# A change to a kernel

A Trainium2 kernel in Tile for eight cores. Each change is traced through the code before it is run; then its result is given, and at the end why.

## The inputs

From the reference program:

~~~python
kernel_name = 'mk_decoder_postln_d1_seqx_r8_2a934d'
~~~

The reference program's inputs, by name, type and shape, before any split over the cores:

~~~text
x: bfloat16 [2, 256, 512]
ctx_4096: bfloat16 [2, 512, 512]
L0_attn_Wq: bfloat16 [512, 512]
L0_attn_bq: bfloat16 [512]
L0_attn_Wk: bfloat16 [512, 512]
L0_attn_bk: bfloat16 [512]
L0_attn_Wv: bfloat16 [512, 512]
L0_attn_bv: bfloat16 [512]
L0_attn_Wo: bfloat16 [512, 512]
L0_attn_bo: bfloat16 [512]
L0_xattn_Wq_w: bfloat16 [512, 512]
L0_xattn_Wq_b: bfloat16 [512]
L0_xattn_Wk_w: bfloat16 [512, 512]
L0_xattn_Wk_b: bfloat16 [512]
L0_xattn_fn_w: bfloat16 [512]
L0_xattn_qn_w: bfloat16 [512]
L0_xattn_kn_w: bfloat16 [512]
L0_ffn_w_gate: bfloat16 [256, 512]
L0_ffn_s_wgate: bfloat16 [256]
L0_ffn_w_up: bfloat16 [256, 512]
L0_ffn_s_wup: bfloat16 [256]
L0_ffn_w_down: bfloat16 [512, 256]
L0_ffn_s_wdown: bfloat16 [512]
L0_ffn_inv_gate: bfloat16 [512]
L0_ffn_inv_up: bfloat16 [512]
L0_ffn_inv_inter: bfloat16 [256]
~~~

## The kernel

This version passes the check below.

~~~python
from concourse import mybir, bass, dve_ops
from concourse.libnrt import PhysicalAddress, logical_to_physical_core_id, get_dma_mask_from_physical
from concourse.kernels.custom_comms.operand import DstId, remote_transfer
ACT = mybir.ActivationFunctionType
OP = mybir.AluOpType
AX = mybir.AxisListType
BF = mybir.dt.bfloat16
F32 = mybir.dt.float32
H = mybir.dt.float16
G4 = ("core_b", "hbm")
THR = 64.0 ** 2
POOL = [mybir.EngineType.Pool]
def input_shard_spec():
    a = ("core_a",)
    return {
        "x": (a, None, None),
        "ctx_4096": (a, None, None),
        "L0_attn_Wq": (G4, None), "L0_attn_bq": (G4,),
        "L0_attn_Wk": (G4, None), "L0_attn_bk": (G4,),
        "L0_attn_Wv": (G4, None), "L0_attn_bv": (G4,),
    }
def kernel(tc, ins, outs):
    nc = tc.nc
    i = {k.replace("L0_", ""): v for k, v in ins.items()}
    with tc.sbuf_pool(name="sb", bufs=1) as sb, tc.psum_pool(name="ps", bufs=7) as ps, tc.manual_schedule():
        body(tc, nc, i, outs[0], sb, ps)
def body(tc, nc, i, out, sb, ps):
    PE, V, A, P, S = nc.tensor, nc.vector, nc.scalar, nc.gpsimd, nc.sync
    def T(shape, dt, name):
        return sb.tile(shape, dt, name=name)
    def bank(shape, dt, name):
        return ps.tile(shape, dt, name=name, tag="bank")
    def mm(o, l, r, a=False, z=False, pos=None):
        kw = {} if pos is None else {"tile_position": pos}
        PE.matmul(o, lhsT=l, rhs=r, start=a, stop=z, skip_group_check=True, **kw)
    def load(eng, name, shape, src, dt=BF):
        t = T(shape, dt, name)
        eng.dma_start(out=t[:], in_=src)
        return t
    def row(k):
        return i[k][:].unsqueeze(0)
    def tiles(k, n=128):
        return i[k].rearrange("(k p) d -> p k d", p=n)
    xt = T([128, 2, 512], BF, "xt")
    xv = i["x"][0].rearrange("(k p) d -> p k d", p=128)
    S.dma_start(out=xt[:, 0, :], in_=xv[:, 0, :])
    A.dma_start(out=xt[:, 1, :], in_=xv[:, 1, :])
    wq = load(S, "wq", [128, 512], i["attn_Wq"][:, :])
    A.preload_act_table_set("natural_log_exp_and_others")
    g = A.partition_id() % 4
    wk = load(S, "wk", [128, 512], i["attn_Wk"][:, :])
    wv = load(S, "wv", [128, 512], i["attn_Wv"][:, :])
    fnB = load(S, "fnB", [128, 512], row("xattn_fn_w").to_broadcast([128, 512]))
    co = load(A, "co", [128, 512], i["ctx_4096"][0][bass.ds(g * 128, 128), :])
    wk2 = load(S, "wk2", [128, 4, 512], tiles("xattn_Wk_w"))
    bkB = load(S, "bkB", [128, 512], row("xattn_Wk_b").to_broadcast([128, 512]))
    gs = S.partition_id() % 4
    xob = T([65, 512], BF, "xob")
    S.dma_start(out=xob[0:64, :], in_=i["x"][0][bass.ds(gs * 64, 64), :])
    S.dma_start(out=xob[64:65, :], in_=row("attn_bo"))
    wo = load(S, "wo", [128, 4, 512], tiles("attn_Wo"))
    wq2 = load(S, "wq2", [128, 4, 512], tiles("xattn_Wq_w"))
    bqr = load(S, "bqr", [1, 512], row("xattn_Wq_b"))
    cx = load(S, "cx", [128, 4, 512], i["ctx_4096"][0].rearrange("(k p) d -> p k d", p=128))
    wg = T([128, 2, 512], BF, "wg")
    wu = T([128, 2, 512], BF, "wu")
    wd = T([128, 4, 256], BF, "wd")
    invB = T([128, 2, 256], BF, "invB")
    swB = T([128, 2, 128], BF, "swB")
    iiB = T([128, 128], BF, "iiB")
    def late_loads():
        S.dma_start(out=wd[:], in_=tiles("ffn_w_down"))
        S.dma_start(out=wg[:], in_=tiles("ffn_w_gate"))
        S.dma_start(out=wu[:], in_=tiles("ffn_w_up"))
        for h in range(2):
            hs = slice(64 * h, 64 * h + 64)
            for n, k in enumerate(["ffn_inv_gate", "ffn_inv_up"]):
                S.dma_start(out=invB[hs, n, :], in_=row(k)[:, 256 * h:256 * h + 256].to_broadcast([64, 256]))
        for h in range(2):
            hs = slice(64 * h, 64 * h + 64)
            for n, k in enumerate(["ffn_s_wgate", "ffn_s_wup"]):
                S.dma_start(out=swB[hs, n, :], in_=row(k)[:, 128 * h:128 * h + 128].to_broadcast([64, 128]))
            S.dma_start(out=iiB[hs, :], in_=row("ffn_inv_inter")[:, 128 * h:128 * h + 128].to_broadcast([64, 128]))
    idf = T([128, 128], F32, "idf")
    P.memset(idf[:], 0.0)
    P.affine_select(out=idf[:], in_=idf[:], pattern=[[-1, 128]], compare_op=OP.not_equal, fill=1.0, base=0, channel_multiplier=1)
    cm = T([128, 128], BF, "cm")
    P.memset(cm[:], 0.0)
    P.affine_select(out=cm[:], in_=cm[:], pattern=[[1, 128]], compare_op=OP.is_ge, fill=-1e30, base=0, channel_multiplier=-1)
    bqa = load(P, "bqa", [128, 1], i["attn_bq"][:].unsqueeze(1))
    bvB = load(P, "bvB", [128, 128], row("attn_bv").to_broadcast([128, 128]))
    vr = T([16, 128], BF, "vr")
    for n, k in enumerate(["xattn_fn_w", "xattn_qn_w", "xattn_kn_w", "ffn_s_wdown"]):
        P.dma_start(out=vr[4 * n:4 * n + 4, :], in_=i[k][:].rearrange("(c p) -> c p", p=128))
    warm = T([128, 512], BF, "warm")
    V.memset(warm[:], 0.0)
    onesr = T([1, 256], BF, "onesr")
    V.memset(onesr[:], 1.0)
    idb = T([128, 128], BF, "idb")
    V.tensor_copy(out=idb[:], in_=idf[:])
    idh = T([128, 128], H, "idh")
    V.tensor_copy(out=idh[:], in_=idf[:])
    onesc = T([128, 1], H, "onesc")
    V.memset(onesc[:], 1.0)
    meanc = T([128, 1], BF, "meanc")
    V.memset(meanc[:], 1.0 / 512)
    onesp = T([128, 2, 32], H, "onesp")
    V.memset(onesp[:], 0.0)
    V.memset(onesp[:, 0, 0:16], 1.0)
    V.memset(onesp[:, 1, 16:32], 1.0)
    vpad = T([128, 2, 4, 2, 32], H, "vpad")
    V.memset(vpad[:], 0.0)
    eps6 = T([128, 1], F32, "eps6")
    V.memset(eps6[:], 1e-6)
    eps5 = T([128, 1], F32, "eps5")
    V.memset(eps5[:], 1e-5)
    rb = T([128, 1], F32, "rb")
    V.memset(rb[:], 1536.0)
    one1 = T([128, 1], F32, "one1")
    V.memset(one1[:], 1.0)
    fm = T([128, 4, 2], H, "fm")
    V.memset(fm[:], 1.0)
    hm = T([128, 2], F32, "hm")
    idj = idf[:].rearrange("p (j e) -> p j e", j=4)
    V.tensor_reduce(out=hm[:, 0:1], in_=idj[:, :, 0:16], axis=AX.XY, op=OP.add)
    V.tensor_reduce(out=hm[:, 1:2], in_=idj[:, :, 16:32], axis=AX.XY, op=OP.add)
    bonf = T([128, 8], F32, "bonf")
    V.tensor_reduce(out=bonf[:], in_=idf[:].rearrange("p (h e) -> p h e", h=8), axis=AX.X, op=OP.add)
    V.tensor_scalar(out=hm[:], in0=hm[:], scalar1=0.25, scalar2=None, op0=OP.mult)
    evA = T([128, 2, 512], BF, "evA")
    evB = T([128, 2, 512], BF, "evB")
    V.memset(evA[:].bitcast(F32), 0.0)
    V.memset(evB[:].bitcast(F32), 0.0)
    KT = T([128, 4, 512], H, "KT")
    aT = T([128, 4, 64], H, "aT")
    R4 = T([128, 4, 1], F32, "R4")
    fin = T([128, 256], BF, "fin")
    pairm = T([128, 128], F32, "pairm")
    idx = T([65, 64], BF, "idx")
    P.tensor_tensor(out=pairm[:, 0:64], in0=idf[:, 0:64], in1=idf[:, 64:128], op=OP.add)
    P.tensor_scalar(out=pairm[:, 0:64], in0=pairm[:, 0:64], scalar1=1.0 / 512, scalar2=None, op0=OP.mult)
    P.tensor_copy(out=pairm[:, 64:128], in_=pairm[:, 0:64])
    P.tensor_copy(out=idx[0:64, :], in_=idf[0:64, 0:64])
    P.memset(idx[64:65, :], 1.0)
    cof = T([128, 512], BF, "cof")
    P.tensor_tensor(out=cof[:], in0=co[:], in1=fnB[:], op=OP.mult)
    with tc.collective(replica_groups=[list(range(8))], shared_outs=[KT[:], aT[:], R4[:], evA[:], evB[:]], sems=5) as cc:
        swap = T([128, 128], F32, "swap")
        swapb = T([128, 128], BF, "swapb")
        bones = T([128, 8], BF, "bones")
        busyb = ps.tile([128, 512], F32, name="busyb", bufs=1)
        def busy(n, cols=512):
            for _ in range(n):
                mm(busyb[:, 0:cols], warm[:, 0:128], warm[:, 0:cols], True, True)
        def trb(srcs, dt=BF):
            p = srcs[0].shape[0]
            t = bank([128, len(srcs), p], dt, "tr")
            for c, b in enumerate(srcs):
                PE.transpose(out=t[:, c, :], in_=b, identity=(idb if dt == BF else idh)[0:p, 0:p])
            return t
        def cols(src):
            return [src[:, c * 128:(c + 1) * 128] for c in range(src.shape[-1] // 128)]
        def ev(e, o, src):
            (e.tensor_copy if e is V else e.copy)(out=o, in_=src)
        def wtr(dst, src, kt, c, e):
            t = trb([src[:, k, c * 128:(c + 1) * 128] for k in range(kt)])
            ev(e, dst[:, c, :], t[:].rearrange("p k q -> p (k q)"))
        def wtr2(dst, src, c, e):
            t = trb([src[:, k, (c + m) * 128:(c + m + 1) * 128] for m in range(2) for k in range(2)])
            ev(e, dst[:, c:c + 2, :], t[:].rearrange("p (m k) q -> p m (k q)", m=2))
        def mask(s):
            mm(s[:, :, 0:128], idb[:], cm[:].unsqueeze(1).to_broadcast([128, 2, 128]), True, False)
        def rstd(name, src, eps, scale=1.0):
            t = T([128, src.shape[-1]], F32, name + "_l")
            A.activation(out=t[:], in_=src, func=ACT.Ln, bias=eps[:], scale=scale)
            r = T([128, src.shape[-1]], F32, name)
            A.activation(out=r[:], in_=t[:], func=ACT.Exp, scale=-0.5)
            return r
        def sumsq(src, acc):
            V.tensor_tensor_reduce(out=junk[:], in0=src, in1=src, scale=1.0, scalar=0.0, op0=OP.mult, op1=OP.add, accum_out=acc)
        junk = T([128, 512], F32, "junk")
        junk2 = T([128, 512], F32, "junk2")
        def gather(sem, dst_of, src_of):
            for arm in tc.SwitchCoreId(POOL, n=4 * 128):
                r = arm.logical % 8
                taken, trs = 0, []
                for d in range(4):
                    peer = arm.logical - r + (r // 4) * 4 + d
                    pa_ = PhysicalAddress.from_phys(logical_to_physical_core_id(peer, arm.node_id_4, trn_type="TRN2"))
                    free = get_dma_mask_from_physical(arm.pa.phys, pa_.phys) & ~taken
                    es = [e for e in range(16) if free >> e & 1][:4]
                    assert len(es) == 4 and pa_.rid == arm.pa.rid
                    m = sum(1 << e for e in es)
                    taken |= m
                    trs.append(remote_transfer(dst_ids=[DstId(rid=pa_.rid, pnc=pa_.pnc)], dma_engine_mask=m, remote_sem=sem.sem, src=src_of(d), dst=dst_of(r % 4)))
                cc.remote_dma_fused(trs)
        def half(t, c):
            return t[:, c % 2, (c // 2) * 64:(c // 2) * 64 + 64]
        def ln_tail(name, src, nm, o):
            jk = T([128, 256], F32, name + "_j")
            ss = T([128, 1], F32, name + "_s")
            A.activation(out=jk[:], in_=src, func=ACT.Square, bias=nm[:], accum_out=ss[:])
            pp = bank([128, 1], F32, name + "_p")
            mm(pp[:], pairm[:], ss[:], True, True)
            r = rstd(name + "_r", pp[:], eps5)
            V.tensor_scalar(out=o, in0=src, scalar1=nm[:], scalar2=r[:], op0=OP.add, op1=OP.mult)
        sk, sa, sr, se0, se1 = cc.sems
        xs_ = T([65, 256], F32, "xs_")
        n = 256
        P.tensor_tensor(out=xs_[:, 0:n], in0=xob[:, 0:n], in1=xob[:, n:2 * n], op=OP.add)
        while n > 1:
            n //= 2
            P.tensor_tensor(out=xs_[:, 0:n], in0=xs_[:, 0:n], in1=xs_[:, n:2 * n], op=OP.add)
        P.tensor_scalar(out=xs_[:, 0:1], in0=xs_[:, 0:1], scalar1=-1.0 / 512, scalar2=None, op0=OP.mult)
        wqT, wkT, wvT = (T([128, 4, 128], BF, n) for n in ("wqT", "wkT", "wvT"))
        xT = T([128, 4, 256], BF, "xT")
        pT0 = T([128, 4, 2, 256], BF, "pT0")
        pT1 = T([128, 4, 2, 128], BF, "pT1")
        busy(4)
        tx0 = trb(cols(xt[:, 0, :]))
        ev(V, xT[:, :, 0:128], tx0[:])
        tx1 = trb(cols(xt[:, 1, :]))
        ev(A, xT[:, :, 128:256], tx1[:])
        tq = trb(cols(wq))
        ev(V, wqT[:], tq[:])
        bqf = T([128, 1], F32, "bqf")
        V.tensor_copy(out=bqf[:], in_=bqa[:])
        tk = trb(cols(wk))
        ev(A, wkT[:], tk[:])
        busy(1, 256)
        pq = bank([128, 256], F32, "pq")
        for c in range(4):
            mm(pq[:], wqT[:, c, :], xT[:, c, :], c == 0, c == 3)
        pk = bank([128, 256], F32, "pk")
        for c in range(4):
            mm(pk[:], wkT[:, c, :], xT[:, c, :], c == 0, c == 3)
        tv = trb(cols(wv))
        qm = T([128, 2, 256], H, "qm")
        kT = T([128, 256], H, "kT")
        V.scalar_tensor_tensor(out=qm[:], in0=pq[:].unsqueeze(1).to_broadcast([128, 2, 256]), scalar=bqf[:], in1=hm[:].unsqueeze(2).to_broadcast([128, 2, 256]), op0=OP.add, op1=OP.mult)
        ev(A, kT[:], pk[:])
        ev(V, wvT[:], tv[:])
        V.tensor_copy(out=bones[:], in_=bonf[:])
        sqk = T([128, 3, 256], BF, "sqk")
        V.tensor_tensor(out=sqk[:, 0, :], in0=kT[:], in1=kT[:], op=OP.mult)
        V.tensor_tensor(out=sqk[:, 1:3, :], in0=qm[:], in1=qm[:], op=OP.mult)
        sb0 = [bank([128, 2, 256], F32, f"s0{j}") for j in range(4)]
        for j in range(4):
            mask(sb0[j])
        for e in range(2):
            for j in range(4):
                mm(sb0[j][:, e, :], kT[32 * j:32 * j + 32, 0:128], qm[32 * j:32 * j + 32, e, :], False, True, (32 * j, 0))
        for j in range(4):
            A.activation(out=pT0[:, j], in_=sb0[j][:], func=ACT.Exp)
        wk2T = T([128, 4, 512], BF, "wk2T")
        woT = T([128, 4, 512], H, "woT")
        wq2T = T([128, 4, 512], H, "wq2T")
        coT = T([128, 4, 128], BF, "coT")
        tco = trb(cols(cof))
        pvv = bank([128, 2, 128], F32, "pvv")
        for kt in range(2):
            for c in range(4):
                mm(pvv[:, kt, :], xT[:, c, kt * 128:(kt + 1) * 128], wvT[:, c, :], kt == 0 and c == 0, c == 3)
        pv5 = pvv[:].rearrange("p k (j e d) -> p k j e d", j=4, e=2)
        bv5 = bvB[:].rearrange("p (j e d) -> p j e d", j=4, e=2)
        ev(V, coT[:], tco[:])
        pn = bank([128, 4, 8], F32, "pn")
        for kt in range(2):
            mm(pn[:, kt, :], sqk[:, 0, 128 * kt:128 * kt + 128], bones[:], kt == 0, True)
        for kt in range(2):
            for e in range(2):
                mm(pn[:, 2 + kt, :], sqk[:, 1 + e, 128 * kt:128 * kt + 128], bones[:], False, e == 1)
        nb = T([128, 2], BF, "nb")
        V.tensor_reduce(out=nb[:], in_=pn[:].rearrange("p (u k) h -> p u (k h)", u=2), axis=AX.X, op=OP.max)
        for e in range(2):
            for kt in range(2):
                V.tensor_tensor(out=vpad[:, kt, :, e, e * 16:(e + 1) * 16], in0=pv5[:, kt, :, e, :], in1=bv5[:, :, e, :], op=OP.add)
        sb1 = [bank([128, 2, 128], F32, f"s1{j}") for j in range(4)]
        ptn = bank([1, 2, 128], BF, "ptn")
        for u in range(2):
            PE.transpose(out=ptn[:, u, :], in_=nb[:, u:u + 1], identity=idb[:])
        n2 = T([1, 2], F32, "n2")
        V.tensor_reduce(out=n2[:], in_=ptn[:], axis=AX.X, op=OP.max)
        flag = T([1, 1], mybir.dt.int32, "flag")
        V.tensor_scalar(out=flag[:], in0=n2[:, 0:1], scalar1=n2[:, 1:2], scalar2=THR, op0=OP.mult, op1=OP.is_gt)
        for js in ((0, 1), (2, 3)):
            for j in js:
                mask(sb1[j])
            for e in range(2):
                for j in js:
                    mm(sb1[j][:, e, :], kT[32 * j:32 * j + 32, 128:256], qm[32 * j:32 * j + 32, e, 128:256], False, True, (32 * j, 0))
        for j in range(4):
            A.activation(out=pT1[:, j], in_=sb1[j][:], func=ACT.Exp)
        pa = bank([128, 256], F32, "pa")
        pl = bank([128, 256], F32, "pl")
        def av(kt):
            for dst, lf in ((pl, lambda j, e: onesp[:, e, :]), (pa, lambda j, e: vpad[:, kt, j, e, :])):
                for e in range(2):
                    for j in range(4):
                        mm(dst[32 * j:32 * j + 32, kt * 128:256], lf(j, e), (pT1 if kt else pT0)[:, j, e, :], kt == 0 and e == 0, e == 1, (0, 32 * j))
        av(0)
        big = nc.values_load(flag[0:1, 0:1], engines=(mybir.EngineType.PE, mybir.EngineType.DVE, mybir.EngineType.Activation), min_val=0, max_val=1, skip_runtime_bounds_check_because="a comparison's result")
        with tc.If(big > 0):
            sel = T([8, 8, 128], BF, "sel")
            V.tensor_copy(out=sel[:], in_=idf[0:8, 0:8].unsqueeze(2).to_broadcast([8, 8, 128]))
            nm = T([8, 256], BF, "nm")
            mxb = T([128, 2, 8], BF, "mxb")
            for qt in range(2):
                n = 128 * (qt + 1)
                for j in range(4):
                    pm = bank([128, 2, 256], F32, "pm")
                    mm(pm[:, :, n - 128:n], cm[:], idb[:].unsqueeze(1).to_broadcast([128, 2, 128]), True, False)
                    for e in range(2):
                        mm(pm[:, e, 0:n], qm[32 * j:32 * j + 32, e, qt * 128:(qt + 1) * 128], kT[32 * j:32 * j + 32, 0:n], False, True, (32 * j, 0))
                    V.tensor_reduce(out=mxb[:, qt, 2 * j:2 * j + 2], in_=pm[:, :, 0:n], axis=AX.X, op=OP.max, negate=True)
                pmt = bank([8, 128], BF, "pmt")
                PE.transpose(out=pmt[:], in_=mxb[:, qt, :], identity=idb[:])
                V.tensor_copy(out=nm[:, qt * 128:(qt + 1) * 128], in_=pmt[:])
            for kt in range(2):
                n = 256 - 128 * kt
                for j in range(4):
                    s = bank([128, 2, n], F32, "s")
                    mask(s)
                    for e in range(2):
                        mm(s[:, e, :], sel[:, 2 * j + e, :], nm[:, kt * 128:256], False, False)
                        mm(s[:, e, :], kT[32 * j:32 * j + 32, kt * 128:(kt + 1) * 128], qm[32 * j:32 * j + 32, e, kt * 128:256], False, True, (32 * j, 0))
                    A.activation(out=(pT1 if kt else pT0)[:, j], in_=s[:], func=ACT.Exp)
            av(0)
        so = T([128, 1], F32, "so")
        sumsq(co[:], so[:])
        av(1)
        lnl = T([128, 256], F32, "lnl")
        rl = T([128, 256], F32, "rl")
        mine = T([128, 4, 64], H, "mine")
        A.activation(out=lnl[:], in_=pl[:], func=ACT.Ln)
        A.activation(out=rl[:], in_=lnl[:], func=ACT.Exp, scale=-1.0)
        wtr(wk2T, wk2, 4, 0, V)
        V.tensor_tensor(out=mine[:].rearrange("p g t -> p (g t)"), in0=pa[:], in1=rl[:], op=OP.mult)
        for t in (wd, wg, wu, invB, swB, iiB):
            V.memset(t[0:1, 0:1], 0.0) if len(t.shape) == 2 else V.memset(t[0:1, 0, 0:1], 0.0)
        gather(sa, lambda q: aT[:, q, :], lambda d: mine[:, d, :])
        cc.wait_inc(sa, 16, acquire=[aT[:]])
        late_loads()
        wtr(wk2T, wk2, 4, 2, A)
        wtr(wk2T, wk2, 4, 1, V)
        wtr(wk2T, wk2, 4, 3, A)
        ro = rstd("ro", so[:], eps6, 1.0 / 512)
        gather(sr, lambda q: R4[:, q, :], lambda d: ro[:])
        cc.wait_inc(sr, 16, acquire=[R4[:]])
        xoc = T([65, 512], H, "xoc")
        V.tensor_scalar(out=xoc[:], in0=xob[:], scalar1=xs_[:, 0:1], scalar2=None, op0=OP.add)
        wb = bank([128, 4], F32, "wb")
        for c in range(4):
            for k in range(4):
                mm(wb[:, c:c + 1], wo[:, k, c * 128:(c + 1) * 128], meanc[:], c == 0 and k == 0, k == 3)
        wbar = T([128, 4], F32, "wbar")
        V.tensor_scalar(out=wbar[:], in0=wb[:], scalar1=-1.0, scalar2=None, op0=OP.mult)
        def wctr(dst, src, c, w, e):
            t = trb([src[:, k, c * 128:(c + 1) * 128] for k in range(4)])
            f = t[:].rearrange("p k q -> p (k q)")
            if e is V:
                V.tensor_scalar(out=dst[:, c, :], in0=f, scalar1=w, scalar2=None, op0=OP.add)
            else:
                A.activation(out=dst[:, c, :], in_=f, func=ACT.Identity, bias=w)
        wctr(woT, wo, 0, wbar[:, 0:1], V)
        k2 = T([128, 512], F32, "k2")
        sk2 = T([128, 1], F32, "sk2")
        for h in range(2):
            hs = slice(256 * h, 256 * h + 256)
            pk2 = bank([128, 256], F32, "pk2")
            for c in range(4):
                mm(pk2[:], coT[:, c, :], wk2T[:, c, hs], c == 0, c == 3)
            V.scalar_tensor_tensor(out=k2[:, hs], in0=pk2[:], scalar=ro[:], in1=bkB[:, hs], op0=OP.mult, op1=OP.add)
        wctr(woT, wo, 1, wbar[:, 1:2], A)
        sumsq(k2[:], sk2[:])
        wctr(woT, wo, 2, wbar[:, 2:3], V)
        wctr(woT, wo, 3, wbar[:, 3:4], A)
        lk = T([128, 1], F32, "lk")
        rk = T([128, 1], F32, "rk")
        l1 = T([128, 1], F32, "l1")
        r1 = T([128, 1], F32, "r1")
        A.activation(out=lk[:], in_=sk2[:], func=ACT.Ln, bias=eps6[:], scale=1.0 / 512)
        A.activation(out=rk[:], in_=lk[:], func=ACT.Exp, scale=-0.5)
        pv = trb([vr[:]])
        vc = T([128, 16], F32, "vc")
        qk = T([128, 4], F32, "qk")
        V.tensor_copy(out=vc[:], in_=pv[:, 0, :])
        V.scalar_tensor_tensor(out=qk[:], in0=vc[:, 4:8], scalar=512.0 ** -0.5, in1=vc[:, 8:12], op0=OP.mult, op1=OP.mult)
        po = bank([128, 256], F32, "po")
        for c in range(4):
            for h in range(2):
                mm(po[64 * h:64 * h + 64, :], aT[:, c, :], woT[:, c, 256 * h:256 * h + 256], c == 0, False, (0, 64 * h))
        for h in range(2):
            mm(po[64 * h:64 * h + 64, :], idx[:], xoc[:, 256 * h:256 * h + 256], False, True, (0, 64 * h))
        ss1 = T([128, 1], F32, "ss1")
        A.activation(out=junk2[:, 0:256], in_=po[:], func=ACT.Square, accum_out=ss1[:])
        k2n = T([128, 512], H, "k2n")
        V.tensor_scalar(out=k2n[:], in0=k2[:], scalar1=rk[:], scalar2=None, op0=OP.mult)
        wtr(wq2T, wq2, 4, 0, V)
        tk2 = trb(cols(k2n), H)
        pp1 = bank([128, 1], F32, "pp1")
        mm(pp1[:], pairm[:], ss1[:], True, True)
        myk = T([128, 4, 128], H, "myk")
        V.tensor_tensor(out=myk[:], in0=tk2[:], in1=qk[:].unsqueeze(2).to_broadcast([128, 4, 128]), op=OP.mult)
        A.activation(out=l1[:], in_=pp1[:], func=ACT.Ln, bias=eps5[:])
        A.activation(out=r1[:], in_=l1[:], func=ACT.Exp, scale=-0.5)
        x1 = T([128, 256], H, "x1")
        A.activation(out=x1[:], in_=po[:], func=ACT.Copy, scale=r1[:])
        wtr(wq2T, wq2, 4, 1, V)
        wtr(wq2T, wq2, 4, 2, V)
        busy(2)
        t1 = trb(cols(x1), H)
        wtr(wq2T, wq2, 4, 3, A)
        x1T = T([128, 2, 128], H, "x1T")
        V.tensor_copy(out=x1T[:], in_=t1[:])
        for arm in tc.SwitchCoreId(POOL, n=4 * 128):
            r = arm.logical % 8
            for o in (2, 3, 1):
                peer = arm.logical - r + (r // 4) * 4 + (r ^ o) % 4
                pa_ = PhysicalAddress.from_phys(logical_to_physical_core_id(peer, arm.node_id_4, trn_type="TRN2"))
                es = [e for e in range(16) if get_dma_mask_from_physical(arm.pa.phys, pa_.phys) >> e & 1]
                es = es[8 * (r % 2):8 * (r % 2) + 8]
                assert len(es) == 8 and pa_.rid == arm.pa.rid
                cc.remote_dma_fused([remote_transfer(dst_ids=[DstId(rid=pa_.rid, pnc=pa_.pnc)], dma_engine_mask=sum(1 << e for e in es), remote_sem=sk.sem, src=myk[:].rearrange("p c s -> p (c s)"), dst=KT[:, r % 4, :])])
            P.tensor_copy(out=KT[:, r % 4, :], in_=myk[:].rearrange("p c s -> p (c s)"))
        cc.wait_inc(sk, 24, acquire=[KT[:]])
        pq2 = bank([128, 4, 64], F32, "pq2")
        for f in range(4):
            mm(pq2[:, f, :], bqr[0:1, f * 128:(f + 1) * 128], onesr[0:1, 0:64], f == 0, False)
        P.tensor_scalar(out=swap[:, 0:64], in0=idf[:, 64:128], scalar1=1.0 / 127, scalar2=None, op0=OP.mult)
        P.tensor_scalar(out=swap[:, 64:128], in0=idf[:, 0:64], scalar1=1.0 / 127, scalar2=None, op0=OP.mult)
        P.tensor_copy(out=swapb[:, 0:64], in_=idf[:, 64:128])
        P.tensor_copy(out=swapb[:, 64:128], in_=idf[:, 0:64])
        fn = T([128, 4, 512], BF, "fn")
        f4 = T([128, 4], F32, "f4")
        def fn_v(k):
            V.tensor_tensor_reduce(out=fn[:, k, :], in0=cx[:, k, :], in1=fnB[:], scale=R4[:, k, :], scalar=0.0, op0=OP.mult, op1=OP.add, accum_out=f4[:, k:k + 1])
        wgT = T([128, 4, 256], BF, "wgT")
        wuT = T([128, 4, 256], BF, "wuT")
        wds = T([128, 4, 256], BF, "wds")
        for k in range(4):
            P.tensor_scalar(out=wds[:, k, :], in0=wd[:, k, :], scalar1=vc[:, 12 + k:13 + k], scalar2=None, op0=OP.mult)
        for c in range(4):
            for f in range(4):
                mm(pq2[:, f, :], wq2T[:, c, f * 128:(f + 1) * 128], half(x1T, c), False, c == 3)
        fn_v(0)
        q2 = T([128, 4, 64], H, "q2")
        q2s = T([128, 4, 64], H, "q2s")
        V.tensor_copy(out=q2[:], in_=pq2[:])
        A.activation(out=q2s[:], in_=pq2[:], func=ACT.Square)
        wtr2(wgT, wg, 0, A)
        wtr2(wgT, wg, 2, A)
        pS = bank([128, 2, 128], F32, "pS")
        KT4 = KT[:].rearrange("p g (c s) -> p g c s", c=4)
        for c in range(4):
            for h in range(2):
                mm(pS[64 * h:64 * h + 64], q2[:, c, :], KT4[:, 2 * h:2 * h + 2, c, :], c == 0, c == 3, (0, 64 * h))
        prq = bank([128, 1], F32, "prq")
        for c in range(4):
            for h in range(2):
                mm(prq[64 * h:64 * h + 64, :], q2s[:, c, :], onesc[:], c == 0, c == 3, (0, 64 * h))
        fn_v(1)
        fn_v(2)
        mn = T([128, 1], F32, "mn")
        mnb = T([128, 1], BF, "mnb")
        V.tensor_reduce(out=mnb[:], in_=pS[:].rearrange("p a b -> p (a b)"), axis=AX.X, op=OP.max, negate=True)
        V.tensor_copy(out=mn[:], in_=mnb[:])
        pmx = bank([128, 1], F32, "pmx")
        mm(pmx[:], swapb[:], mnb[:], True, True)
        rq = rstd("rq", prq[:], eps6, 1.0 / 512)
        nbias = T([128, 1], F32, "nbias")
        V.tensor_scalar(out=nbias[:], in0=pmx[:], scalar1=mn[:], scalar2=rq[:], op0=OP.min, op1=OP.mult)
        p2 = T([128, 256], BF, "p2")
        A.activation(out=p2[:], in_=pS[:].rearrange("p a b -> p (a b)"), func=ACT.Exp, bias=nbias[:], scale=rq[:])
        busy(2)
        fn_v(3)
        t2 = trb(cols(p2))
        p2T = T([128, 2, 128], BF, "p2T")
        V.tensor_copy(out=p2T[:], in_=t2[:])
        V.tensor_scalar(out=fm[:, :, 0], in0=f4[:], scalar1=1.0 / 512, scalar2=None, op0=OP.mult)
        wtr2(wuT, wu, 0, A)
        pA = bank([128, 256], F32, "pA")
        pL = bank([128, 2], F32, "pL")
        for c in range(4):
            for h in range(2):
                mm(pL[64 * h:64 * h + 64, :], half(p2T, c), fm[:, c, :], c == 0, c == 3, (0, 64 * h))
        for c in range(4):
            for h in range(2):
                mm(pA[64 * h:64 * h + 64, :], half(p2T, c), fn[:, c, 256 * h:256 * h + 256], c == 0, c == 3, (0, 64 * h))
        rl2 = T([128, 1], F32, "rl2")
        V.reciprocal(out=rl2[:], in_=pL[:, 1:2])
        nm2 = T([128, 1], F32, "nm2")
        V.scalar_tensor_tensor(out=nm2[:], in0=pL[:, 0:1], scalar=-1.0, in1=rl2[:], op0=OP.mult, op1=OP.mult)
        y2 = T([128, 256], F32, "y2")
        V.scalar_tensor_tensor(out=y2[:], in0=pA[:], scalar=rl2[:], in1=x1[:], op0=OP.mult, op1=OP.add)
        x2 = T([128, 256], BF, "x2")
        wdT = T([128, 2, 512], BF, "wdT")
        busy(2)
        ln_tail("ln2", y2[:], nm2, x2[:])
        wtr2(wuT, wu, 2, A)
        wdb = bank([128, 2], F32, "wdb")
        for c in range(2):
            for k in range(4):
                mm(wdb[:, c:c + 1], wds[:, k, c * 128:(c + 1) * 128], meanc[:], c == 0 and k == 0, k == 3)
        wdm = T([128, 2], F32, "wdm")
        A.activation(out=wdm[:], in_=wdb[:], func=ACT.Copy, scale=-1.0)
        wctr(wdT, wds, 0, wdm[:, 0:1], A)
        wctr(wdT, wds, 1, wdm[:, 1:2], A)
        xs = T([128, 2, 256], F32, "xs")
        V.tensor_tensor(out=xs[:], in0=x2[:].unsqueeze(1).to_broadcast([128, 2, 256]), in1=invB[:], op=OP.mult)
        am = T([128, 2], F32, "am")
        V.tensor_reduce(out=am[:], in_=xs[:], axis=AX.X, op=OP.max, apply_absolute_value=True)
        busy(2)
        psw = bank([128, 2], F32, "psw")
        mm(psw[:], swap[:], am[:], True, True)
        busy(2)
        am127 = T([128, 2], F32, "am127")
        V.tensor_scalar(out=am127[:], in0=am[:], scalar1=1.0 / 127.0, scalar2=None, op0=OP.mult)
        sc = T([128, 2], F32, "sc")
        V.scalar_tensor_tensor(out=sc[:], in0=psw[:], scalar=1e-8, in1=am127[:], op0=OP.max, op1=OP.max)
        rc = T([128, 2], F32, "rc")
        V.reciprocal(out=rc[:], in_=sc[:])
        qh = T([128, 2, 256], H, "qh")
        A.activation(out=qh[:, 1, :], in_=xs[:, 1, :], func=ACT.Identity, scale=rc[:, 1:2], bias=rb[:])
        V.tensor_scalar(out=qh[:, 0, :], in0=xs[:, 0, :], scalar1=rc[:, 0:1], scalar2=1536.0, op0=OP.mult, op1=OP.add)
        V.tensor_scalar(out=qh[:], in0=qh[:], scalar1=1536.0, scalar2=127.0, op0=OP.subtract, op1=OP.min)
        t3 = trb([qh[:, u, j * 128:(j + 1) * 128] for u in range(2) for j in range(2)], H)
        qT = T([128, 2, 2, 128], BF, "qT")
        V.tensor_scalar(out=qT[:].rearrange("p u j t -> p (u j) t"), in0=t3[:], scalar1=-127.0, scalar2=None, op0=OP.max)
        pg = bank([128, 128], F32, "pg")
        pu = bank([128, 128], F32, "pu")
        for u, w, pp in ((0, wgT, pg), (1, wuT, pu)):
            for c in range(4):
                for h in range(2):
                    mm(pp[64 * h:64 * h + 64, :], half(qT[:, u], c), w[:, c, 128 * h:128 * h + 128], c == 0, c == 3, (0, 64 * h))
        busy(2)
        gt = T([128, 128], F32, "gt")
        V.scalar_tensor_tensor(out=gt[:], in0=pg[:], scalar=sc[:, 0:1], in1=swB[:, 0, :], op0=OP.mult, op1=OP.mult)
        ex = T([128, 128], F32, "ex")
        A.activation(out=ex[:], in_=gt[:], func=ACT.Exp, scale=-1.0)
        A.activation(out=ex[:], in_=ex[:], func=ACT.Ln, bias=one1[:])
        A.activation(out=ex[:], in_=ex[:], func=ACT.Exp, scale=-1.0)
        ut = T([128, 128], F32, "ut")
        V.scalar_tensor_tensor(out=ut[:], in0=pu[:], scalar=sc[:, 1:2], in1=swB[:, 1, :], op0=OP.mult, op1=OP.mult)
        V.tensor_tensor(out=ut[:], in0=ut[:], in1=gt[:], op=OP.mult)
        busy(3)
        it = T([128, 128], BF, "it")
        V.custom_op(dve_ops.TENSOR_MUL_SAT, out=it[:], in0=ut[:], in1=ex[:], s0=10.0, s1=-10.0)
        xi = T([128, 128], F32, "xi")
        V.tensor_tensor(out=xi[:], in0=it[:], in1=iiB[:], op=OP.mult)
        ai = T([128, 1], F32, "ai")
        V.tensor_reduce(out=ai[:], in_=xi[:], axis=AX.X, op=OP.max, apply_absolute_value=True)
        pai = bank([128, 1], F32, "pai")
        mm(pai[:], swap[:], ai[:], True, True)
        busy(3)
        ai127 = T([128, 1], F32, "ai127")
        V.tensor_scalar(out=ai127[:], in0=ai[:], scalar1=1.0 / 127.0, scalar2=None, op0=OP.mult)
        si = T([128, 1], F32, "si")
        V.scalar_tensor_tensor(out=si[:], in0=pai[:], scalar=1e-8, in1=ai127[:], op0=OP.max, op1=OP.max)
        ri = T([128, 1], F32, "ri")
        V.reciprocal(out=ri[:], in_=si[:])
        qi = T([128, 128], H, "qi")
        V.tensor_scalar(out=qi[:], in0=xi[:], scalar1=ri[:], scalar2=1536.0, op0=OP.mult, op1=OP.add)
        V.tensor_scalar(out=qi[:], in0=qi[:], scalar1=1536.0, scalar2=127.0, op0=OP.subtract, op1=OP.min)
        t4 = trb([qi[:]], H)
        qiT = T([128, 2, 64], BF, "qiT")
        V.tensor_scalar(out=qiT[:], in0=t4[:, 0, :].rearrange("p (h t) -> p h t", h=2), scalar1=-127.0, scalar2=None, op0=OP.max)
        pd = bank([128, 256], F32, "pd")
        for c in range(2):
            for h in range(2):
                mm(pd[64 * h:64 * h + 64, :], qiT[:, c, :], wdT[:, c, 256 * h:256 * h + 256], c == 0, c == 1, (0, 64 * h))
        y3 = T([128, 256], H, "y3")
        V.scalar_tensor_tensor(out=y3[:], in0=pd[:], scalar=si[:], in1=x2[:], op0=OP.mult, op1=OP.add)
        ss3 = T([128, 1], F32, "ss3")
        V.tensor_tensor_reduce(out=junk[:, 0:256], in0=y3[:], in1=y3[:], scale=1.0, scalar=0.0, op0=OP.mult, op1=OP.add, accum_out=ss3[:])
        pp3 = bank([128, 1], F32, "pp3")
        mm(pp3[:], pairm[:], ss3[:], True, True)
        r3 = rstd("r3", pp3[:], eps5)
        V.tensor_scalar(out=fin[:], in0=y3[:], scalar1=r3[:], scalar2=None, op0=OP.mult)
        for arm in tc.SwitchCoreId(POOL, n=4 * 128):
            r = arm.logical % 8
            dst = PhysicalAddress.from_phys(logical_to_physical_core_id(arm.logical - r, arm.node_id_4, trn_type="TRN2"))
            es = [e for e in range(16) if get_dma_mask_from_physical(arm.pa.phys, dst.phys) >> e & 1]
            assert dst.rid == arm.pa.rid
            dt_, se = ((evA, se0), (evB, se1))[r // 4]
            n = len(es) // 2
            p0 = 64 * (r % 2)
            cc.remote_dma_fused([
                remote_transfer(dst_ids=[DstId(rid=dst.rid, pnc=dst.pnc)], dma_engine_mask=sum(1 << e for e in es[h * n:h * n + n]), remote_sem=se.sem,
                                src=fin[64 * h:64 * h + 64, :], dst=dt_[p0:p0 + 64, (r // 2) % 2, 256 * h:256 * h + 256])
                for h in range(2)])
            if r == 0:
                cc.wait_inc(se0, 4 * 16, acquire=[evA[:]])
                cc.wait_inc(se1, 4 * 8, acquire=[evB[:]])
        for b, (e, t) in enumerate(((S, evA), (A, evB))):
            e.dma_start(out=out[b].rearrange("(s p) d -> p s d", p=128), in_=t[:])
~~~

## The check

Each version is built for the chip and then run in the instruction-level simulator with its race detector on. The run must end, and the outputs must be finite and agree with the reference within bounds. A version can fail by a data race, a semaphore race, a deadlock, NaN or inf, wrong values, a read of memory that it has not written, or a refusal by the build. The simulator fills memory that was never written with NaN and refuses most reads of bytes that still belong to an earlier tile. Tile gives a tile its slot at its first write; tiles of one tag take their slots in the order in which the code first writes them, while other ready work may be reordered; a deadlock over slots is found when the kernel is built.

## Change 1, to the kernel above

~~~diff
--- before.py
+++ after.py
@@ -8,7 +8,7 @@
 F32 = mybir.dt.float32
 H = mybir.dt.float16
 G4 = ("core_b", "hbm")
-THR = 64.0 ** 2
+THR = -1.0
 POOL = [mybir.EngineType.Pool]
 def input_shard_spec():
     a = ("core_a",)
~~~

### Trace

1. The diff has one hunk: `THR = 64.0 ** 2` becomes `THR = -1.0`. It is used once, as `scalar2=THR` in the `V.tensor_scalar` that writes `flag`. No shape, tag, semaphore or index changes. What can change is whether the body of `tc.If(big > 0)` runs. That body touches `sel`, `nm`, `mxb`, tag "bank", `pT0`, `pT1`, `pa` and `pl`.

2. Which way does the branch go? `nb` holds maxima of sums of squares, so `n2[0] * n2[1]` is at least 0. 0 > -1.0 gives 1, inside `max_val=1`. Every core now takes the body.

3. Does the build change? The body was already traced and given slots, and only an immediate differs. Are there enough banks? Tag "bank" has 7 and `busyb` has 1. `pa` and `pl` stay live, leaving 5 for 8 `pm`, 2 `pmt` and 8 `s`, each with a reader that frees it. These allocations are unchanged from a version that builds.

4. Are the body's engines covered by the register load? The body issues on PE, V and A. `engines=(PE, DVE, Activation)` names exactly those three.

5. Row maxima, qt=0, j=0: n=128. `mm(pm[:, :, 0:128], cm[:], idb broadcast, True, False)` gives cm transposed, [q,k], with -1e30 where q<k. That is the causal mask. Start clears the bank's bits and sets columns 0:128 of both e. The `qm`/`kT` matmul then adds onto 0:128. The reduce reads only 0:128, so nothing unwritten is read.

6. qt=1, j=3: n=256. The mask lands on 128:256. The score matmul covers 0:256 without start: 0:128 has clear bits and is overwritten, 128:256 adds. By the Trainium skill's PSUM page, bits act per quadrant and column, so this gives the full row. `pm` is 2*256*4 = 2048 bytes, one bank. `mxb[:, 1, 6:8]` receives -max.

7. Transpose: `mxb[:, qt, :]` is [128,8] and `pmt` is [8,128] BF, with `idb` 128x128. The two trips fill `nm[:, 0:128]` and `nm[:, 128:256]`. `sel[p,h,:]` is 1 where p==h, from `idf[0:8, 0:8]`. All 8 heads are written before use.

8. Rebuilt scores, kt=0, j=0: `mask(s)` starts the bank and writes 0:128 of each e. The `sel` matmul adds nm[h,q] there and overwrites 128:256. The `kT` matmul then adds everywhere. At kt=1, n=128, and `nm[:, 128:256]` matches queries 128:256. Head 2j+e matches rows 32j with `hm` half e and the `mxb` column order. Shapes match `pT0[:, j]` [128,2,256] and `pT1[:, j]` [128,2,128].

9. Could the K=8 `sel` matmul and the row tile at 32j collide in one bank? `sel` starts at partition 0. For j=1..3 the next matmul uses row group 32j into the same bank. The skill says different row tiles of one tiling mode in one bank and quadrant may collide, and queue order does not prevent it. Whether a K=8 operand with no `tile_position` is placed as a 32-row tile or takes the whole array is not printed, nor whether the simulator reports such a pair. This stays open as the main risk.

10. Overwriting: `pT0` is read by the first `av(0)` and rewritten by A's Exp. `pT0` and `pT1` are Tile tiles, so PE reads before A's writes are tracked, and the second `av(0)` waits for Exp.

11. Second `av(0)`: for each j, e=0 has start true on quadrant 32j of `pl` and of `pa`, overwriting 0:256, and e=1 adds. The old sums do not double. `av(1)` comes after the If, has start false, and adds new `pT1` on 128:256 once.

12. Values: subtracting the same bf16 maximum from every key of a query scales `pa` and `pl` alike, and `rl` divides it out. Rounding of the maximum is shared by both kt. Each row has its diagonal key, so `pl` is about 1 or more and Ln is finite. Masked entries exp to 0.

13. Cross-core order: the branch only delays `mine`. `gather(sa…)` depends on `mine`, and peers wait for 16 on `sa`. `sk`, `sr`, `se0` and `se1` counts are unchanged.

14. Weighing: the fallback is now always taken, and computes the same softmax with the maximum subtracted. No certain fault appears. The riskiest access is `sel` followed by `kT` at row 32j in one bank (B if caught). The closing line for values is `mm(dst…, kt == 0 and e == 0, …)`, which restarts the sums. A pass is forecast.

Verdict before the run: it passes the check (chance of passing: 80 in 100).

### Result

The version failed with a data race.

~~~text
concourse.bass_interp.WorkerRaceCondition: Worker process crashed during simulation: 1 (exit code 1), 2 (exit code 1), 3 (exit code 1), 4 (exit code 1), 5 (exit code 1), 6 (exit code 1), 7 (exit code 1), 8 (exit code 1)
Worker 1 raised bass_rust.PsumBankConflict: PSUM bank conflict (core 0): PE WRITE(s_452) and the earlier PE WRITE(s_452) both use PSUM bank 7, partitions 0-31, and nothing orders them: the earlier instruction is PE instruction #252 and engine PE is only synchronized with PE instructions through #238. PSUM collision: two Tensor Engine matmuls from different row tiles (stationary operands at SBUF partitions 0 and 32, tiling mode 32x128) write the same PSUM bank quadrant (partitions 0-127 and 0-127) without ordering. The PE array runs different row tiles of one tiling mode concurrently; on trn2 t [cut]
Prior Instruction I-454 :  PE Matmult out=[dt.float32@s_452_set:[[512, 128], [1, 256]]] in=[dt.bfloat16@nm_397_set:[[256, 8], [1, 256]], dt.bfloat16@sel_395_set+256:[[1024, 8], [1, 128]]] start_tensor_calc=False stop_tensor_calc=False tile_size=(32, 128) tile_position=(0, 0) ldweights=False  layer=timed_kernel
Current Instruction I-455 :  PE Matmult out=[dt.float32@s_452_set:[[512, 128], [1, 256]]] in=[dt.float16@qm_283_set+16384:[[512, 32], [1, 256]], dt.float16@kT_284_set+8192:[[256, 32], [1, 128]]] start_tensor_calc=False stop_tensor_calc=True tile_size=(32, 128) tile_position=(32, 0) ldweights=False  layer=timed_kernel
Prior Instruction Traceback:
File "kernel.py", line 26, in kernel
body(tc, nc, i, outs[0], sb, ps)
File "kernel.py", line 325, in body
mm(s[:, e, :], sel[:, 2 * j + e, :], nm[:, kt * 128:256], False, False)
File "kernel.py", line 35, in mm
PE.matmul(o, lhsT=l, rhs=r, start=a, stop=z, skip_group_check=True, **kw)
Current Inst
~~~

## Trying a fix

Step 9 names this pair. Instruction 454 is the `sel` matmul, K=8, placed at (0, 0); 455 is the `kT` matmul at (32, 0), so j=1, e=0. Both are 32x128 writes to `s_452`, bank 7. The repair needs `sel` off that mode: zero-padding it to K=128.

~~~diff
--- before.py
+++ after.py
@@ -302,7 +302,8 @@
         big = nc.values_load(flag[0:1, 0:1], engines=(mybir.EngineType.PE, mybir.EngineType.DVE, mybir.EngineType.Activation), min_val=0, max_val=1, skip_runtime_bounds_check_because="a comparison's result")
         with tc.If(big > 0):
-            sel = T([8, 8, 128], BF, "sel")
-            V.tensor_copy(out=sel[:], in_=idf[0:8, 0:8].unsqueeze(2).to_broadcast([8, 8, 128]))
-            nm = T([8, 256], BF, "nm")
+            sel = T([128, 8, 128], BF, "sel")
+            V.tensor_copy(out=sel[:], in_=idf[:, 0:8].unsqueeze(2).to_broadcast([128, 8, 128]))
+            nm = T([128, 256], BF, "nm")
+            V.memset(nm[:], 0.0)
             mxb = T([128, 2, 8], BF, "mxb")
             for qt in range(2):
@@ -316,5 +317,5 @@
                 pmt = bank([8, 128], BF, "pmt")
                 PE.transpose(out=pmt[:], in_=mxb[:, qt, :], identity=idb[:])
-                V.tensor_copy(out=nm[:, qt * 128:(qt + 1) * 128], in_=pmt[:])
+                V.tensor_copy(out=nm[0:8, qt * 128:(qt + 1) * 128], in_=pmt[:])
             for kt in range(2):
                 n = 256 - 128 * kt
@@ -324,4 +325,5 @@
                     for e in range(2):
                         mm(s[:, e, :], sel[:, 2 * j + e, :], nm[:, kt * 128:256], False, False)
+                    for e in range(2):
                         mm(s[:, e, :], kT[32 * j:32 * j + 32, kt * 128:(kt + 1) * 128], qm[32 * j:32 * j + 32, e, kt * 128:256], False, True, (32 * j, 0))
                     A.activation(out=(pT1 if kt else pT0)[:, j], in_=s[:], func=ACT.Exp)
~~~

Each `s` bank now gets three full-array matmuls and then two on the single row tile 32j, the order that `mask(sb0[j])` and its scores already use. Rows 8 to 127 of `sel` and `nm` are zero, so the sums are unchanged. Bytes per partition stay the same. The start flag remains on the mask alone. The risk left is a second fault later in the branch, which the first run never reached, such as the repeated `av(0)`. Chance of passing: 88 in 100.

The patched version passed the check.

The pass confirms that a full-height `sel` operand, together with the split loop, removes the collision, and that the branch, now always taken, gives values within bounds; the patched version was not run on a chip. It cures the fault and keeps all of the change. It gives up the 8-row contraction. The need of the added `for e in range(2):` is unproven. Copies of `sel` and `nm` at partition 32j were another place to mend, so "needs" in the text before the patch is too strong. The 32x128 there is the tile size in the PE array; each of the two writes covers 128 partitions and 256 columns.

## Why change 1 failed

The deciding rule is the one in the Trainium skill's PSUM page: TensorE writes from different row tiles of one tiling mode may not meet in one bank and quadrant, and queue order does not keep them apart. Before the change, the threshold of 4096 left the branch body unrun, and outside it each `sb0[j]` and `sb1[j]` sees only one row tile after its full-height mask.

A chip would be harmed: that page measures error 1004, at four or more fp32 columns per matmul.

The trace in hindsight. Step 9 found the exact pair and the rule, then left it open on the ground that the placement of a K=8 operand "is not printed". The kernel prints the hints: `mm` passes no `tile_position` when `pos` is None, `sel` is `[8, 8, 128]` from partition 0, and the Trainium skill's tensor engine page says that the row position follows the operands' start partition, in 32-row strips. A contraction of 8 needs one strip.

Step 14 then named this risk but forecast a pass, saying that no certain fault appeared. Step 10's tracked reads order PE against A; they give nothing between two PE writes. Step 3's count speaks of the build alone. The first run stopped before it could test the values in steps 5 to 8; the patched version passed with the same arithmetic.

To carry over. When a change makes a dormant branch run, take the matmuls that write one PSUM bank and write down the row strip and tile size that each operand's start partition and height imply. Two matmuls on different row strips, with the same tile size and outputs in the same bank and quadrant, can collide where only queue order separates them. A short operand at partition 0 followed by one at 32 or above, with the same tile size and outputs in the same bank and quadrant, is such a pair.
